# A change to a kernel

A Trainium2 kernel in raw Bass. Each change is traced through the code before it is run; then its result is given, and at the end why.

## The inputs

From the reference program:

~~~python
kernel_name = 'mk_seq_postln_d1_jaxref_r8_4c72c0'
~~~

The reference program's inputs, by name, type and shape:

~~~text
L0_attn_x: float32 [2, 2048, 128]
L0_attn_time_decay: float32 [128]
L0_attn_time_first: float32 [128]
L0_attn_w_tk: float32 [128, 128]
L0_attn_w_tv: float32 [128, 128]
L0_attn_w_tr: float32 [128, 128]
L0_attn_w_ck: float32 [128, 512]
L0_attn_w_cv: float32 [512, 128]
L0_attn_w_cr: float32 [128, 128]
L0_attn_ln1_g: float32 [128]
L0_attn_ln1_b: float32 [128]
L0_attn_ln2_g: float32 [128]
L0_attn_ln2_b: float32 [128]
L0_attn_mix_k: float32 [1, 1, 128]
L0_attn_mix_v: float32 [1, 1, 128]
L0_attn_mix_r: float32 [1, 1, 128]
L0_attn_cmix_k: float32 [1, 1, 128]
L0_attn_cmix_r: float32 [1, 1, 128]
L0_ffn_wg: float32 [128, 8]
L0_ffn_w1: float32 [8, 128, 512]
L0_ffn_b1: float32 [8, 512]
L0_ffn_w2: float32 [8, 512, 128]
L0_ffn_b2: float32 [8, 128]
~~~

## The kernel

This version passes the check below. Parts that the changes do not touch are left out, as marked.

~~~python
from contextlib import ExitStack
import concourse.bass as bass
from concourse import mybir
ALU = mybir.AluOpType
ACT = mybir.ActivationFunctionType
AX = mybir.AxisListType
F32 = mybir.dt.float32
BF16 = mybir.dt.bfloat16
U32 = mybir.dt.uint32
P = 128
LN_EPS = 1e-05
NEG_INF = -1e38
BIG = 3e38
W_, U_, G1, B1, G2, B2, MK, MV, MR, CK, CR = range(11)
NVEC = 11
def rwkv_moe_kernel(nc, x, time_decay, time_first, w_tk, w_tv, w_tr, w_ck, w_cv, w_cr,
                    ln1_g, ln1_b, ln2_g, ln2_b, mix_k, mix_v, mix_r, cmix_k, cmix_r,
                    wg, w1, b1, w2, b2, out):
    B, T, C = x.shape
    E, _, F = w1.shape
    N = B * T
    TILE = P
    CH = 512
    TPC = CH // TILE
    NCH = N // CH
    CPB = T // CH
    FB = F // P
    CAP = (N + E - 1) // E
# ... lines 29 to 41 stand in the diff
        def sem(name):
            return ctx.enter_context(nc.semaphore(name))
        def bank(name):
            return ctx.enter_context(nc.psum_tensor(name, [P, 512], F32))
# ... lines 46 to 52 stand in the diff
        wm_sb = sb("wm_sb", [P, 4, 2, C])
        wck_sb = sb("wck_sb", [P, F])
        wcv_sb = sb("wcv_sb", [P, FB, C])
        wg_sb = sb("wg_sb", [P, E])
        w1_sb = sb("w1_sb", [P, E, F])
        w2_sb = sb("w2_sb", [P, E, FB, C])
        b2_sb = sb("b2_sb", [P, E, C])
        ident = sb("ident", [P, P])
# ... lines 61 to 68 stand in the diff
        fill = sb("fill", [P, SPE, ROW])
        hT = sb("hT", [P, B, T + 1])
        h2T = sb("h2T", [P, B, T + 1])
        def two(name, shape, dt=F32):
            return [sb(f"{name}{i}", shape, dt) for i in range(2)]
        mv1, mv2, mv3 = two("mv1", [P, TPC, 2]), two("mv2", [P, TPC, 2]), two("mv3", [P, TPC, 2])
        st = two("st", [P, TPC, 6])
        lnw = sb("lnw", [P, 3, 2, 4, TPC])
        xn = two("xn", [P, TPC, C])
# ... lines 78 to 80 left out
        G = two("G", [P, CH])
        EF = two("EF", [P, 2, CH])
        LS = two("LS", [P, CH])
        AB = two("AB", [P, 2, CH])
        V = two("V", [P, CH])
        TH = two("TH", [P, CH])
        THR = two("THR", [P, CH])
        Y = two("Y", [P, CH])
        x1 = two("x1", [P, TPC, C])
        x2n = two("x2n", [P, TPC, C])
        cx = two("cx", [P, CH])
        rl = two("rl", [P, CH])
        kk = two("kk", [P, FB, CH])
        thc = two("thc", [P, TPC, C])
        z = two("z", [P, TPC, C])
        rows = two("rows", [P, TPC, ROW])
        drp = two("drp", [P, TPC, C])
        dsc = sb("dsc", [P, 3, TPC])
        x3T = sb("x3T", [P, CH])
        mx = sb("mx", [P, TPC])
        lg = sb("lg", [P, TPC, E])
        ex = sb("ex", [P, TPC, E])
        sm = sb("sm", [P, TPC])
        cand = sb("cand", [P, TPC, E])
        eidx = sb("eidx", [P, TPC])
        oh = sb("oh", [P, TPC, E], BF16)
        ohs = sb("ohs", [P, 2, E], BF16)
# ... lines 108 to 124 stand in the diff
            r0 r1 rexp rsum rgate rcand ridx oh rankmm ohs rloc8 rloc rkeep rslot rsub rsc sidx
            e_T e_x e_h e_g e_y e_yb e_z e_st e_mv e_norm e_tid""".split()
# ... lines 127 to 155 stand in the diff
            sp.dma_start(x_sb[:, 1], xf[1]).then_inc(x_in[1], 16)
# ... lines 157 to 166 stand in the diff
                sp.dma_start(w2_sb[:, e, :, :], w2[e].rearrange("(f p) c -> p f c", p=P)).then_inc(s("we_in"), 16)
            sp.dma_start(b2_sb[:, :, :], b2.partition_broadcast(P)).then_inc(s("we_in"), 16)
# ... lines 169 to 182 stand in the diff
        W_EXP = 16 * (1 + E + 1)
        @block.gpsimd
        def _(pool):
            g = nc.gpsimd
            g.memset(fill[:, :, :], 0.0).then_inc(s("fillset"), 1)
# ... lines 188 to 190 left out
            g.memset(tri[:, :], 1.0).then_inc(s("id0"), 1)
            g.memset(ones[:, :], 1.0).then_inc(s("cst"), 1)
            g.memset(mhalf[:, :], -0.5).then_inc(s("cst"), 1)
            pool.wait_ge(s("id0"), 2)
            g.affine_select(out=ident[:, :], in_=ident[:, :], compare_op=ALU.not_equal, fill=1.0, base=0,
# ... lines 196 to 204 stand in the diff
            step = [0]
            def link(ins):
# ... lines 207 to 216 stand in the diff
                    last = g.tensor_scalar(dst(j), src(j), w[:, 1, j:j + 1], w[:, 3, j:j + 1], ALU.mult, ALU.add)
                last.then_inc(done, 1)
            def ln1(c):
# ... lines 220 to 224 left out
            def x1s(c):
                p = c % 2
                pool.wait_ge(s("ln2_mv"), c + 1)
                if c >= 2:
                    pool.wait_ge(s("x2nT"), c - 1)
# ... lines 230 to 243 stand in the diff
                link(g.tensor_tensor(dsc[:, 1, :], dsc[:, 0, :], mhalf[:, :], ALU.pow))
                if c >= 2:
                    pool.wait_ge(dout[p], 16 * (c // 2))
                pool.wait_ge(s("x3"), c + 1)
                for j in range(TPC):
# ... lines 249 to 264 stand in the diff
                pool.wait_ge(s("e_tid"), e + 1)
                if e == 0:
                    pool.wait_ge(dout[0], 16 * NCH // 2)
                    pool.wait_ge(dout[1], 16 * NCH // 2)
                for j in range(SPE):
                    g.indirect_dma_start(out=out_rows, out_offset=bass.IndirectOffsetOnAxis(ap=tid[p][:, j:j + 1], axis=0),
# ... lines 271 to 287 stand in the diff
                if c == 0:
                    act.wait_ge(s("vcol"), 1)
                a.activation(hT[:, b, t:t + CH], ps_ta[:, :], ACT.Identity, scale=vcol[:, G1:G1 + 1],
# ... lines 291 to 313 stand in the diff
                a.activation(THR[p][:, :], ps_vr[:, :], ACT.Tanh, scale=0.5).then_inc(s("thr"), 1)
            def x1s(c):
                p = c % 2
                b, t = cols(c)
                act.wait_ge(s("x2nT"), c + 1)
                if c == 0:
                    act.wait_ge(s("hzero"), 2)
                a.activation(h2T[:, b, t:t + CH], ps_ta[:, :], ACT.Identity, scale=vcol[:, G2:G2 + 1],
                             bias=vcol[:, B2:B2 + 1]).then_inc(s("h2T"), 1)
                act.wait_ge(s("h2T"), c + 1)
                if c >= 2:
# ... lines 325 to 337 stand in the diff
                a.activation(thc[c % 2][:, :, :].rearrange("p j c -> p (j c)"), ps_cr[:, :], ACT.Tanh,
                             scale=0.5).then_inc(s("thc"), 1)
            def outs(c):
                act.wait_ge(s("x3T_mm"), c + 1)
                if c >= 1:
                    act.wait_ge(s("lgmm"), c)
                a.activation(x3T[:, :], ps_tb[:, :], ACT.Copy).then_inc(s("x3T"), 1)
# ... lines 345 to 352 stand in the diff
                if e >= 2:
                    act.wait_ge(s("e_h"), FB * (e - 1))
                a.activation(eT[p][:, :], [ps_ta, ps_tb][p][:, :], ACT.Copy).then_inc(s("e_x"), 1)
                if e >= 2:
# ... lines 357 to 363 stand in the diff
            v = nc.vector
            for b in range(B):
                v.memset(hT[:, b, 0:1], 0.0).then_inc(s("mset"), 1)
            for b in range(B):
                v.memset(h2T[:, b, 0:1], 0.0).then_inc(s("hzero"), 1)
            v.memset(ohs[:, 0, :], 0.0).then_inc(s("ohs"), 1)
            dve.wait_ge(s("vt"), 1)
            v.tensor_copy(vcol[:, :], ps_k[:, 0:NVEC + E * FB]).then_inc(s("vcol"), 1)
            dve.wait_ge(s("vcol"), 1)
            v.tensor_scalar(omix[:, :], vcol[:, MK:MK + 5], -1.0, 1.0, ALU.mult, ALU.add).then_inc(s("wmix"), 1)
            v.tensor_scalar(nuh[:, :], vcol[:, U_:U_ + 1], -0.5, None, ALU.mult).then_inc(s("wmix"), 1)
# ... lines 375 to 400 left out
            def mscan(c):
                p = c % 2
                carry(c, Mx, NEG_INF, s("m0"))
                dve.wait_ge(s("kmm"), c + 1)
                v.tensor_tensor_scan(Mx[p][:, 1:CH + 1], vcol[:, W_:W_ + 1].broadcast_to([P, CH]), ps_k[:, :],
                                     Mx[p][:, 0:1], ALU.add, ALU.max).then_inc(s("mscan"), 1)
                dve.wait_ge(s("mscan"), c + 1)
# ... lines 408 to 419 stand in the diff
                p = c % 2
# ... lines 421 to 437 stand in the diff
                v.tensor_tensor(Y[p][:, :], Ax[p][:, 0:CH], V[p][:, :], ALU.subtract).then_inc(s("df"), 1)
                dve.wait_ge(s("df"), c + 1)
                dve.wait_ge(s("th"), c + 1)
                v.scalar_tensor_tensor(Y[p][:, :], TH[p][:, :], 1.0, Y[p][:, :], ALU.add, ALU.mult)\
                    .then_inc(s("q"), 1)
                dve.wait_ge(s("q"), c + 1)
                v.scalar_tensor_tensor(Y[p][:, :], Y[p][:, :], 0.5, V[p][:, :], ALU.mult, ALU.add)\
                    .then_inc(s("y"), 1)
                dve.wait_ge(s("y"), c + 1)
                dve.wait_ge(s("thr"), c + 1)
                v.scalar_tensor_tensor(Y[p][:, :], THR[p][:, :], 1.0, Y[p][:, :], ALU.add, ALU.mult)\
                    .then_inc(s("ry"), 1)
            def x1s(c):
# ... lines 451 to 455 left out
                v.scalar_tensor_tensor(x1[p][:, :, :].rearrange("p j c -> p (j c)"), ps_tb[:, :], 0.5,
                                       x_sb[:, c].rearrange("p j c -> p (j c)"), ALU.mult, ALU.add)\
                    .then_inc(s("x1"), 1)
                dve.wait_ge(s("x1"), c + 1)
# ... lines 460 to 466 stand in the diff
                v.scalar_tensor_tensor(cx[p][:, :], h2T[:, b, t:t + CH], vcol[:, CK:CK + 1], cx[p][:, :],
# ... lines 468 to 478 stand in the diff
                dve.wait_ge(s("thc"), c + 1)
                if c >= 2:
                    dve.wait_ge(s("x3"), c - 1)
                zf = z[p][:, :, :].rearrange("p j c -> p (j c)")
                v.scalar_tensor_tensor(zf, thc[p][:, :, :].rearrange("p j c -> p (j c)"), 1.0, ps_cv[:, :],
                                       ALU.add, ALU.mult).then_inc(s("p2"), 1)
                dve.wait_ge(s("p2"), c + 1)
                dve.wait_ge(s("xx"), c + 1)
                v.scalar_tensor_tensor(zf, zf, 0.5, x_sb[:, c].rearrange("p j c -> p (j c)"),
                                       ALU.mult, ALU.add).then_inc(s("zz"), 1)
                dve.wait_ge(s("zz"), c + 1)
# ... lines 490 to 574 stand in the diff
                last.then_inc(done, 1)
            def mixed(dst, r, b, t, done):
# ... lines 577 to 632 stand in the diff
                    for f in range(FB):
# ... lines 634 to 650 stand in the diff
                ohf = oh[:, :, :].rearrange("p j e -> p (j e)")
                t_.matmul(ps_cr[:, R:2 * R], tri[:, :], ohf, start=True, stop=False)
                t_.matmul(ps_cr[:, R:2 * R].rearrange("p (j e) -> p j e", e=E), ones[:, :],
                          ohs[:, c % 2:c % 2 + 1, :].broadcast_to([P, TPC, E]), start=False, stop=False)
                for i in range(TPC - 1):
                    last = t_.matmul(ps_cr[:, R + (i + 1) * E:2 * R].rearrange("p (j e) -> p j e", e=E), ones[:, :],
# ... lines 657 to 664 stand in the diff
                pe.wait_ge(s("e_g"), FB * (e + 1))
# ... lines 666 to 690 stand in the diff
_INS = ['L0_attn_x', 'L0_attn_time_decay', 'L0_attn_time_first', 'L0_attn_w_tk', 'L0_attn_w_tv', 'L0_attn_w_tr',
        'L0_attn_w_ck', 'L0_attn_w_cv', 'L0_attn_w_cr', 'L0_attn_ln1_g', 'L0_attn_ln1_b', 'L0_attn_ln2_g',
# ... lines 693 to 712 left out
~~~

## The check

Each version is built for the chip and then run in the instruction-level simulator with its race detector on. The run must end, and the outputs must be finite and agree with the reference within bounds. A version can fail by a data race, a semaphore race, a deadlock, NaN or inf, wrong values, a read of memory that it has not written, or a refusal by the build. The simulator fills memory that was never written with NaN and refuses most reads of bytes that still belong to an earlier tile.

## Change 1, to the kernel above

~~~diff
--- before.py
+++ after.py
@@ -29,13 +29,12 @@
     SPE = CAP // TILE
     ROW = C + 2
     GATE, TOK = C, C + 1
-    TRASH = E * CAP
     assert C == P and CAP == CH and F == 4 * P
     xf = x.rearrange("b (k j p) c -> (b k) p j c", p=TILE, j=TPC)
     of = out.rearrange("b (k j p) c -> (b k) p j c", p=TILE, j=TPC)
     out_rows = out.rearrange("b t c -> (b t) c")
-    disp = nc.dram_tensor("disp", [TRASH + N, ROW], F32, kind="Internal").ap()
-    disp_t = disp[0:TRASH, :].rearrange("(e j p) r -> e p j r", p=TILE, j=SPE)
+    disp = nc.dram_tensor("disp", [E * CAP, ROW], F32, kind="Internal").ap()
+    disp_t = disp[:, :].rearrange("(e j p) r -> e p j r", p=TILE, j=SPE)
     with ExitStack() as ctx:
         def sb(name, shape, dt=F32):
             return ctx.enter_context(nc.sbuf_tensor(name, shape, dt))
@@ -46,7 +45,10 @@
         ps_k, ps_vr, ps_ta, ps_tb = bank("ps_k"), bank("ps_vr"), bank("ps_ta"), bank("ps_tb")
         ps_h = [bank("ps_h0"), bank("ps_h1")]
         ps_cv, ps_cr = bank("ps_cv"), bank("ps_cr")
-        x_sb = sb("x_sb", [P, NCH, TPC, C])
+        ps_e = [ps_h[0], ps_h[1], ps_k, ps_vr]
+        x_raw = sb("x_raw", [P, E * SPE * ROW])
+        x_sb = x_raw[:, 0:N // P * C].rearrange("p (k j c) -> p k j c", j=TPC, c=C)
+        er = x_raw[:, :].rearrange("p (e j r) -> p e j r", j=SPE, r=ROW)
         vrows = sb("vrows", [NVEC + E * FB, P])
         vcol = sb("vcol", [P, NVEC + E * FB])
         wt_sb = sb("wt_sb", [P, 4, C])
@@ -61,8 +63,7 @@
         tri = sb("tri", [P, P], BF16)
         ones = sb("ones", [P, P], BF16)
         mhalf = sb("mhalf", [P, TPC])
-        iota_e = sb("iota_e", [P, TPC, E])
-        iota_e8 = sb("iota_e8", [P, TPC, E])
+        iota_m = sb("iota_m", [P, TPC, E])
         tokf = sb("tokf", [P, NCH, TPC])
         omix = sb("omix", [P, 5])
         nuh = sb("nuh", [P, 1])
@@ -108,17 +109,17 @@
         ohr = sb("ohr", [P, E])
         loc8 = sb("loc8", [P, TPC, E])
         loc = sb("loc", [P, TPC])
-        keep = sb("keep", [P, TPC])
+        pen = sb("pen", [P, TPC])
         slot = sb("slot", [P, TPC])
         sidx = two("sidx", [P, TPC], U32)
-        er, eT = rows, V
+        eT = V
         tid = two("tid", [P, SPE], U32)
         S = {}
         def s(name):
             if name not in S:
                 S[name] = sem(name)
             return S[name]
-        names = """w_in we_in v_in vt vcol cst id0 fillset disp_fill out_drop wmix mset hzero
+        names = """tokc rst3 kkd kka relu0 relu1 eclamp e_rst w_in we_in v_in vt vcol cst id0 fillset disp_fill out_drop wmix mset hzero
             ln1_st ln1_mv ln_pool xn xnT hT kmm vmm rmm m0 mscan gdone efin efexp s0 sscan lns
             delta abin abexp th v_sb thr bv a0 ascan df q y ry ryT x1 ln2_st ln2_mv x2n x2nT h2T
             cx ck hmm relu kk crmm thc cvmm p2 zz ln3_st ln3_mv xx x3 drop x3T_mm x3T lgmm
@@ -127,29 +128,32 @@
         for n_ in names:
             s(n_)
         x_in = [sem(f"x_in{c}") for c in range(NCH)]
-        e_in = [sem(f"e_in{i}") for i in range(2)]
+        e_in = [sem(f"e_in{e}") for e in range(E)]
         scat = [sem(f"scat{i}") for i in range(2)]
         osc = [sem(f"osc{i}") for i in range(2)]
         dout = [sem(f"dout{i}") for i in range(2)]
-        STAGES = [("sscan", 2), ("y", 3), ("ln1", 0), ("x1", 3), ("kk", 4), ("delta", 2), ("out", 4),
-                  ("mscan", 1), ("route", 4)]
-        STEPS = NCH + max(l for _, l in STAGES)
+        AT = dict(ln1=0.30, kmm=0.50, m=0.95, s=1.25, vmm=1.40, d=1.62, y1=2.10, y2=2.35, x1=2.60, ck=3.20,
+                  cr=3.35, cv=3.50, z=3.85, n3=4.15, r1=4.45, r2=4.60)
+        ORDER = sorted((c + at, n, c) for n, (s_, at) in enumerate(AT.items()) for c in range(NCH))
+        STAGES = list(AT)
         def run(fns):
-            for i in range(STEPS):
-                for n_, lag in STAGES:
-                    if n_ in fns and 0 <= i - lag < NCH:
-                        fns[n_](i - lag)
+            for _, n, c in ORDER:
+                if STAGES[n] in fns:
+                    fns[STAGES[n]](c)
+        def before(stage, at, c):
+            here = (c + AT[at], STAGES.index(at))
+            return sum((k + AT[stage], STAGES.index(stage)) < here for k in range(NCH))
+        def freed(eng, at, c, *users):
+            for stage, read in users:
+                n = before(stage, at, c)
+                if n:
+                    eng.wait_ge(read, n)
         def cols(c):
             b, k = divmod(c, CPB)
             return b, k * CH + 1
         block = ctx.enter_context(nc.Block())
         @block.sync
         def _(sp):
-            for r, v_ in enumerate((time_decay, time_first, ln1_g, ln1_b, ln2_g, ln2_b)):
-                sp.dma_start(vrows[r:r + 1, :], v_.rearrange("(a c) -> a c", a=1)).then_inc(s("v_in"), 16)
-            for r, v_ in enumerate((mix_k, mix_v, mix_r, cmix_k, cmix_r)):
-                sp.dma_start(vrows[6 + r:7 + r, :], v_.rearrange("a b c -> (a b) c")).then_inc(s("v_in"), 16)
-            sp.dma_start(vrows[NVEC:, :], b1.rearrange("e (j p) -> (e j) p", p=P)).then_inc(s("v_in"), 16)
             sp.dma_start(x_sb[:, 0], xf[0]).then_inc(x_in[0], 16)
             for r, w_ in enumerate((w_tk, w_tv, w_tr, w_cr)):
                 sp.dma_start(wt_sb[:, r, :], w_).then_inc(s("w_in"), 16)
@@ -157,10 +161,11 @@
             sp.dma_start(wck_sb[:, :], w_ck).then_inc(s("w_in"), 16)
             sp.dma_start(wcv_sb[:, :, :], w_cv.rearrange("(f p) c -> p f c", p=P)).then_inc(s("w_in"), 16)
             sp.dma_start(wg_sb[:, :], wg).then_inc(s("w_in"), 16)
+            sp.dma_start(x_sb[:, 2], xf[2]).then_inc(x_in[2], 16)
             sp.wait_ge(s("fillset"), 2)
             for e in range(E):
                 sp.dma_start(disp_t[e], fill[:, :, :]).then_inc(s("disp_fill"), 16)
-            for c in range(2, NCH):
+            for c in range(3, NCH):
                 sp.dma_start(x_sb[:, c], xf[c]).then_inc(x_in[c], 16)
             sp.dma_start(w1_sb[:, :, :], w1.rearrange("e c f -> c e f")).then_inc(s("we_in"), 16)
             for e in range(E):
@@ -169,14 +174,10 @@
             for c in range(NCH):
                 sp.wait_ge(s("drop"), c + 1)
                 sp.dma_start(of[c], drp[c % 2][:, :, :]).then_inc(dout[c % 2], 16)
+            sp.wait_ge(scat[0], 16 * TPC * NCH // 2)
+            sp.wait_ge(scat[1], 16 * TPC * NCH // 2)
             for e in range(E):
-                if e == 0:
-                    sp.wait_ge(scat[0], 16 * TPC * NCH // 2)
-                    sp.wait_ge(scat[1], 16 * TPC * NCH // 2)
-                if e >= 2:
-                    sp.wait_ge(s("e_z"), e - 1)
-                    sp.wait_ge(s("e_tid"), e - 1)
-                sp.dma_start(er[e % 2][:, :, :], disp_t[e]).then_inc(e_in[e % 2], 16)
+                sp.dma_start(er[:, e], disp_t[e]).then_inc(e_in[e], 16)
             sp.wait_ge(dout[0], 16 * NCH // 2)
             sp.wait_ge(dout[1], 16 * NCH // 2)
         W_ATT = 16 * 7
@@ -196,9 +197,7 @@
                             pattern=[[-1, P]], channel_multiplier=1).then_inc(s("cst"), 1)
             g.affine_select(out=tri[:, :], in_=tri[:, :], compare_op=ALU.is_gt, fill=0.0, base=0,
                             pattern=[[1, P]], channel_multiplier=-1).then_inc(s("cst"), 1)
-            g.iota(iota_e[:, :, :], pattern=[[0, TPC], [1, E]], base=0, channel_multiplier=0,
-                   allow_small_or_imprecise_dtypes=True).then_inc(s("cst"), 1)
-            g.iota(iota_e8[:, :, :], pattern=[[0, TPC], [1, E]], base=E, channel_multiplier=0,
+            g.iota(iota_m[:, :, :], pattern=[[0, TPC], [1, E]], base=-E, channel_multiplier=0,
                    allow_small_or_imprecise_dtypes=True).then_inc(s("cst"), 1)
             g.iota(tokf[:, :, :], pattern=[[CH, NCH], [TILE, TPC]], base=0, channel_multiplier=1,
                    allow_small_or_imprecise_dtypes=True).then_inc(s("cst"), 1)
@@ -207,10 +206,16 @@
                 step[0] += 1
                 ins.then_inc(s("ln_pool"), 1)
                 pool.wait_ge(s("ln_pool"), step[0])
+            def rstd(w, mv, done=None):
+                link(g.tensor_scalar(w[:, 0, :], mv[:, :, 1], 1.0, LN_EPS, ALU.mult, ALU.add))
+                last = g.tensor_tensor(w[:, 1, :], w[:, 0, :], mhalf[:, :], ALU.pow)
+                if done is None:
+                    link(last)
+                else:
+                    last.then_inc(done, 1)
             def norm(k, p, mv, src, dst, done):
                 w = lnw[:, k, p]
-                link(g.tensor_scalar(w[:, 0, :], mv[:, :, 1], 1.0, LN_EPS, ALU.mult, ALU.add))
-                link(g.tensor_tensor(w[:, 1, :], w[:, 0, :], mhalf[:, :], ALU.pow))
+                rstd(w, mv)
                 link(g.tensor_tensor(w[:, 2, :], mv[:, :, 0], w[:, 1, :], ALU.mult))
                 link(g.tensor_scalar(w[:, 3, :], w[:, 2, :], -1.0, 0.0, ALU.mult, ALU.add))
                 for j in range(TPC):
@@ -230,14 +235,17 @@
                 norm(1, p, mv2[p], lambda j: x1[p][:, j, :], lambda j: x2n[p][:, j, :], s("x2n"))
                 pool.wait_ge(s("xn"), c + 1)
                 g.tensor_tensor(x_sb[:, c], x_sb[:, c], x1[p][:, :, :], ALU.add).then_inc(s("xx"), 1)
-            def outs(c):
-                p = c % 2
+            def zs(c):
                 pool.wait_ge(s("ln3_mv"), c + 1)
+                rstd(lnw[:, 2, c % 2], mv3[c % 2], s("rst3"))
+            def n3(c):
+                p = c % 2
+                w = lnw[:, 2, p]
+                pool.wait_ge(s("rst3"), c + 1)
                 if c >= 2:
                     pool.wait_ge(scat[p], 16 * TPC * (c // 2))
-                    pool.wait_ge(s("x3T_mm"), c - 1)
-                norm(2, p, mv3[p], lambda j: z[p][:, j, :], lambda j: rows[p][:, j, 0:C], s("x3"))
-                w = lnw[:, 2, p]
+                g.tensor_scalar(rows[p][:, :, TOK], tokf[:, c, :], 1.0, 0.0, ALU.mult, ALU.add)\
+                    .then_inc(s("tokc"), 1)
                 link(g.tensor_tensor(dsc[:, 0, :], w[:, 1, :], w[:, 1, :], ALU.mult))
                 link(g.tensor_tensor(dsc[:, 1, :], dsc[:, 0, :], mv3[p][:, :, 1], ALU.mult))
                 link(g.tensor_scalar(dsc[:, 0, :], dsc[:, 1, :], 1.0, LN_EPS, ALU.mult, ALU.add))
@@ -249,16 +257,18 @@
                     last = g.tensor_scalar(drp[p][:, j, :], rows[p][:, j, 0:C], dsc[:, 1, j:j + 1], 0.0,
                                            ALU.mult, ALU.add)
                 last.then_inc(s("drop"), 1)
-            def route(c):
+            def r2(c):
                 p = c % 2
                 if c == 0:
                     pool.wait_ge(s("disp_fill"), 16 * E)
-                pool.wait_ge(s("rgate"), 2 * c + 2)
+                pool.wait_ge(s("rgate"), c + 1)
+                pool.wait_ge(s("tokc"), c + 1)
                 pool.wait_ge(s("sidx"), c + 1)
                 for j in range(TPC):
                     g.indirect_dma_start(out=disp[:, :], out_offset=bass.IndirectOffsetOnAxis(ap=sidx[p][:, j:j + 1], axis=0),
-                                         in_=rows[p][:, j, :], in_offset=None).then_inc(scat[p], 16)
-            run({"ln1": ln1, "x1": x1s, "out": outs, "route": route})
+                                         in_=rows[p][:, j, :], in_offset=None, bounds_check=E * CAP - 1,
+                                         oob_is_err=False).then_inc(scat[p], 16)
+            run({"ln1": ln1, "x1": x1s, "z": zs, "n3": n3, "r2": r2})
             def send(e):
                 p = e % 2
                 pool.wait_ge(s("e_norm"), e + 1)
@@ -271,17 +281,21 @@
                                          in_=xn[p][:, j, :], in_offset=None, bounds_check=N - 1,
                                          oob_is_err=False).then_inc(osc[p], 16)
             for e in range(E):
-                p = e % 2
                 pool.wait_ge(s("e_mv"), e + 1)
-                if e >= 2:
-                    pool.wait_ge(osc[p], 16 * SPE * (e // 2))
-                norm(0, p, mv1[p], lambda j: z[p][:, j, :], lambda j: xn[p][:, j, :], s("e_norm"))
-                send(e)
+                rstd(lnw[:, 0, e % 2], mv1[e % 2], s("e_rst"))
+                if e >= 1:
+                    send(e - 1)
+            send(E - 1)
             pool.wait_ge(osc[0], 16 * SPE * E // 2)
             pool.wait_ge(osc[1], 16 * SPE * E // 2)
         @block.scalar
         def _(act):
             a = nc.scalar
+            for r, v_ in enumerate((time_decay, time_first, ln1_g, ln1_b, ln2_g, ln2_b)):
+                act.dma_start(vrows[r:r + 1, :], v_.rearrange("(a c) -> a c", a=1)).then_inc(s("v_in"), 16)
+            for r, v_ in enumerate((mix_k, mix_v, mix_r, cmix_k, cmix_r)):
+                act.dma_start(vrows[6 + r:7 + r, :], v_.rearrange("a b c -> (a b) c")).then_inc(s("v_in"), 16)
+            act.dma_start(vrows[NVEC:, :], b1.rearrange("e (j p) -> (e j) p", p=P)).then_inc(s("v_in"), 16)
             def ln1(c):
                 b, t = cols(c)
                 act.wait_ge(s("xnT"), c + 1)
@@ -291,23 +305,32 @@
                              bias=vcol[:, B1:B1 + 1]).then_inc(s("hT"), 1)
             def mscan(c):
                 p = c % 2
+                act.wait_ge(s("gdone"), c + 1)
+                if c >= 2:
+                    act.wait_ge(s("sscan"), c - 1)
+                a.activation(EF[p][:, 1, :], G[p][:, :], ACT.Exp, scale=-1.0)
                 act.wait_ge(s("efin"), c + 1)
-                a.activation(EF[p][:, 0, :], EF[p][:, 0, :], ACT.Exp)
-                a.activation(EF[p][:, 1, :], EF[p][:, 1, :], ACT.Exp, scale=-1.0).then_inc(s("efexp"), 1)
+                a.activation(EF[p][:, 0, :], EF[p][:, 0, :], ACT.Exp).then_inc(s("efexp"), 1)
             def sscan(c):
                 p = c % 2
                 act.wait_ge(s("sscan"), c + 1)
                 a.activation(LS[p][:, :], Sx[p][:, 0:CH], ACT.Ln).then_inc(s("lns"), 1)
             def delta(c):
                 p = c % 2
+                act.wait_ge(s("delta"), c + 1)
+                if c >= 2:
+                    act.wait_ge(s("ascan"), c - 1)
+                    act.wait_ge(s("q"), c - 1)
+                a.activation(AB[p][:, 1, :], LS[p][:, :], ACT.Exp, scale=-1.0)
+                act.wait_ge(s("abin"), c + 1)
+                a.activation(AB[p][:, 0, :], AB[p][:, 0, :], ACT.Exp).then_inc(s("abexp"), 1)
+                a.activation(TH[p][:, :], LS[p][:, :], ACT.Tanh, scale=0.5, bias=nuh[:, 0:1]).then_inc(s("th"), 1)
+            def vmm(c):
+                p = c % 2
                 act.wait_ge(s("vmm"), c + 1)
                 if c >= 2:
                     act.wait_ge(s("y"), c - 1)
                 a.activation(V[p][:, :], ps_vr[:, :], ACT.Copy).then_inc(s("v_sb"), 1)
-                act.wait_ge(s("abin"), c + 1)
-                a.activation(AB[p][:, 0, :], AB[p][:, 0, :], ACT.Exp)
-                a.activation(AB[p][:, 1, :], AB[p][:, 1, :], ACT.Exp, scale=-1.0).then_inc(s("abexp"), 1)
-                a.activation(TH[p][:, :], LS[p][:, :], ACT.Tanh, scale=0.5, bias=nuh[:, 0:1]).then_inc(s("th"), 1)
                 act.wait_ge(s("rmm"), c + 1)
                 if c >= 2:
                     act.wait_ge(s("ry"), c - 1)
@@ -325,13 +348,22 @@
                     act.wait_ge(s("hmm"), FB * (c - 1))
                 a.activation(cx[p][:, :], h2T[:, b, t - 1:t - 1 + CH], ACT.Copy,
                              scale=omix[:, 3:4]).then_inc(s("cx"), 1)
-            def kks(c):
-                for f in range(FB):
-                    n = FB * c + f
-                    act.wait_ge(s("hmm"), n + 1)
-                    if n >= 2:
-                        act.wait_ge(s("kk"), n - 1)
-                    a.activation(rl[n % 2][:, :], ps_h[n % 2][:, :], ACT.Relu).then_inc(s("relu"), 1)
+            def ck(c):
+                for i in range(FB // 2):
+                    n = FB // 2 * c + i
+                    act.wait_ge(s("hmm"), FB * c + 2 * i + 1)
+                    if n >= 1:
+                        act.wait_ge(s("kkd"), n)
+                    a.activation(rl[0][:, :], ps_h[0][:, :], ACT.Relu).then_inc(s("relu0"), 1)
+                    act.wait_ge(s("hmm"), FB * c + 2 * i + 2)
+                    if n >= 1:
+                        act.wait_ge(s("kka"), n)
+                    a.activation(rl[1][:, :], ps_h[1][:, :], ACT.Relu).then_inc(s("relu1"), 1)
+                    if i == 0 and c >= 2:
+                        act.wait_ge(s("cvmm"), c - 1)
+                    act.wait_ge(s("relu1"), n + 1)
+                    a.activation(kk[c % 2][:, 2 * i + 1, :], rl[1][:, :], ACT.Square).then_inc(s("kka"), 1)
+            def cr(c):
                 act.wait_ge(s("crmm"), c + 1)
                 if c >= 2:
                     act.wait_ge(s("p2"), c - 1)
@@ -345,8 +377,8 @@
             def route(c):
                 act.wait_ge(s("r1"), c + 1)
                 a.activation(ex[:, :, :], lg[:, :, :], ACT.Exp).then_inc(s("rexp"), 1)
-            run({"sscan": sscan, "ln1": ln1, "delta": delta, "kk": kks, "mscan": mscan, "out": outs,
-                 "x1": x1s, "route": route})
+            run({"ln1": ln1, "m": mscan, "s": sscan, "vmm": vmm, "d": delta, "x1": x1s, "ck": ck, "cr": cr,
+                 "n3": outs, "r1": route})
             for e in range(E):
                 p = e % 2
                 act.wait_ge(s("e_T"), e + 1)
@@ -357,7 +389,7 @@
                     act.wait_ge(s("e_y"), e - 1)
                 for f in range(FB):
                     act.wait_ge(s("e_h"), FB * e + f + 1)
-                    a.activation(kk[p][:, f, :], ps_h[f % 2][:, :], ACT.Gelu_apprx_tanh,
+                    a.activation(kk[p][:, f, :], ps_e[f][:, :], ACT.Gelu_apprx_tanh,
                                  bias=vcol[:, NVEC + e * FB + f:NVEC + e * FB + f + 1]).then_inc(s("e_g"), 1)
         @block.vector
         def _(dve):
@@ -408,12 +440,13 @@
                 v.scalar_tensor_tensor(G[p][:, :], Mx[p][:, 0:CH], vcol[:, W_:W_ + 1], ps_k[:, :],
                                        ALU.add, ALU.subtract).then_inc(s("gdone"), 1)
                 dve.wait_ge(s("gdone"), c + 1)
-                v.tensor_scalar(EF[p][:, 0, :], G[p][:, :], 0.0, None, ALU.min)
-                v.tensor_scalar(EF[p][:, 1, :], G[p][:, :], 0.0, None, ALU.max).then_inc(s("efin"), 1)
+                v.tensor_scalar(EF[p][:, 0, :], G[p][:, :], 0.0, None, ALU.min).then_inc(s("efin"), 1)
             def sscan(c):
                 p = c % 2
                 carry(c, Sx, 1.0, s("s0"))
                 dve.wait_ge(s("efexp"), c + 1)
+                v.tensor_scalar(EF[p][:, 1, :], EF[p][:, 1, :], 1.0, None, ALU.min).then_inc(s("eclamp"), 1)
+                dve.wait_ge(s("eclamp"), c + 1)
                 v.tensor_tensor_scan(Sx[p][:, 1:CH + 1], EF[p][:, 0, :], EF[p][:, 1, :], Sx[p][:, 0:1],
                                      ALU.mult, ALU.add).then_inc(s("sscan"), 1)
             def delta(c):
@@ -421,17 +454,19 @@
                 dve.wait_ge(s("lns"), c + 1)
                 v.tensor_tensor(LS[p][:, :], LS[p][:, :], G[p][:, :], ALU.add).then_inc(s("delta"), 1)
                 dve.wait_ge(s("delta"), c + 1)
-                v.tensor_scalar(AB[p][:, 0, :], LS[p][:, :], 0.0, None, ALU.min)
-                v.tensor_scalar(AB[p][:, 1, :], LS[p][:, :], 0.0, None, ALU.max).then_inc(s("abin"), 1)
+                v.tensor_scalar(AB[p][:, 0, :], LS[p][:, :], 0.0, None, ALU.min).then_inc(s("abin"), 1)
             def ys(c):
                 p = c % 2
                 carry(c, Ax, 0.0, s("a0"))
                 dve.wait_ge(s("abexp"), c + 1)
                 dve.wait_ge(s("v_sb"), c + 1)
-                v.tensor_tensor(AB[p][:, 1, :], AB[p][:, 1, :], V[p][:, :], ALU.mult).then_inc(s("bv"), 1)
+                v.scalar_tensor_tensor(AB[p][:, 1, :], AB[p][:, 1, :], 1.0, V[p][:, :], ALU.min, ALU.mult)\
+                    .then_inc(s("bv"), 1)
                 dve.wait_ge(s("bv"), c + 1)
                 v.tensor_tensor_scan(Ax[p][:, 1:CH + 1], AB[p][:, 0, :], AB[p][:, 1, :], Ax[p][:, 0:1],
                                      ALU.mult, ALU.add).then_inc(s("ascan"), 1)
+            def y2(c):
+                p = c % 2
                 dve.wait_ge(s("ascan"), c + 1)
                 if c >= 2:
                     dve.wait_ge(s("ryT"), c - 1)
@@ -460,7 +495,7 @@
                 if c >= 2:
                     dve.wait_ge(s("x2n"), c - 1)
                 stats(c, lambda j: x1[p][:, j, :], mv2[p], s("ln2_st"), s("ln2_mv"))
-            def kks(c):
+            def ck(c):
                 p = c % 2
                 b, t = cols(c)
                 dve.wait_ge(s("cx"), c + 1)
@@ -468,11 +503,10 @@
                                        ALU.mult, ALU.add).then_inc(s("ck"), 1)
                 if c >= 2:
                     dve.wait_ge(s("cvmm"), c - 1)
-                for f in range(FB):
-                    n = FB * c + f
-                    dve.wait_ge(s("relu"), n + 1)
-                    v.tensor_tensor(kk[p][:, f, :], ps_h[n % 2][:, :], rl[n % 2][:, :], ALU.mult)\
-                        .then_inc(s("kk"), 1)
+                for i in range(FB // 2):
+                    dve.wait_ge(s("relu0"), FB // 2 * c + i + 1)
+                    v.tensor_tensor(kk[p][:, 2 * i, :], ps_h[0][:, :], rl[0][:, :], ALU.mult)\
+                        .then_inc(s("kkd"), 1)
             def outs(c):
                 p = c % 2
                 dve.wait_ge(s("cvmm"), c + 1)
@@ -490,85 +524,98 @@
                 if c >= 2:
                     dve.wait_ge(s("drop"), c - 1)
                 stats(c, lambda j: z[p][:, j, :], mv3[p], s("ln3_st"), s("ln3_mv"))
-            def route(c):
+            def n3(c):
+                p = c % 2
+                dve.wait_ge(s("rst3"), c + 1)
+                if c >= 2:
+                    dve.wait_ge(scat[p], 16 * TPC * (c // 2))
+                    dve.wait_ge(s("drop"), c - 1)
+                for j in range(TPC):
+                    last = v.tensor_scalar(rows[p][:, j, 0:C], z[p][:, j, :], mv3[p][:, j, 0:1],
+                                           lnw[:, 2, p, 1, j:j + 1], ALU.subtract, ALU.mult)
+                last.then_inc(s("x3"), 1)
+            def wide(t):
+                return t.unsqueeze(2).broadcast_to([P, TPC, E])
+            def r1(c):
                 p = c % 2
                 lps = ps_cr[:, 0:TPC * E].rearrange("p (j e) -> p j e", e=E)
-                rps = ps_cr[:, TPC * E:2 * TPC * E].rearrange("p (j e) -> p j e", e=E)
-                def wide(t):
-                    return t.unsqueeze(2).broadcast_to([P, TPC, E])
                 dve.wait_ge(s("lgmm"), c + 1)
                 v.tensor_reduce(mx[:, :], lps, AX.X, ALU.max).then_inc(s("r0"), 1)
                 dve.wait_ge(s("r0"), c + 1)
                 v.tensor_tensor(lg[:, :, :], lps, wide(mx[:, :]), ALU.subtract).then_inc(s("r1"), 1)
                 dve.wait_ge(s("r1"), c + 1)
-                v.tensor_scalar(cand[:, :, :], lg[:, :, :], 0.0, -float(E), ALU.is_equal, ALU.mult)\
+                v.scalar_tensor_tensor(cand[:, :, :], lg[:, :, :], 0.0, iota_m[:, :, :], ALU.is_equal, ALU.mult)\
                     .then_inc(s("rcand"), 1)
-                dve.wait_ge(s("rcand"), 2 * c + 1)
-                v.tensor_tensor(cand[:, :, :], cand[:, :, :], iota_e8[:, :, :], ALU.add).then_inc(s("rcand"), 1)
-                dve.wait_ge(s("rcand"), 2 * c + 2)
+                dve.wait_ge(s("rcand"), c + 1)
                 v.tensor_reduce(eidx[:, :], cand[:, :, :], AX.X, ALU.min).then_inc(s("ridx"), 1)
                 dve.wait_ge(s("ridx"), c + 1)
-                v.tensor_tensor(oh[:, :, :], iota_e[:, :, :], wide(eidx[:, :]), ALU.is_equal).then_inc(s("oh"), 1)
+                v.tensor_tensor(oh[:, :, :], iota_m[:, :, :], wide(eidx[:, :]), ALU.is_equal).then_inc(s("oh"), 1)
+            def r2(c):
+                p = c % 2
+                rps = ps_cr[:, TPC * E:2 * TPC * E].rearrange("p (j e) -> p j e", e=E)
                 dve.wait_ge(s("rexp"), c + 1)
                 v.tensor_reduce(sm[:, :], ex[:, :, :], AX.X, ALU.add).then_inc(s("rsum"), 1)
-                dve.wait_ge(s("rsum"), c + 1)
-                dve.wait_ge(s("x3"), c + 1)
-                v.reciprocal(rows[p][:, :, GATE], sm[:, :]).then_inc(s("rgate"), 1)
-                v.tensor_copy(rows[p][:, :, TOK], tokf[:, c, :]).then_inc(s("rgate"), 1)
-                dve.wait_ge(s("oh"), c + 1)
-                v.tensor_reduce(ohr[:, :], oh[:, :, :].rearrange("p j e -> p e j"), AX.X, ALU.add)\
-                    .then_inc(s("rloc8"), 1)
-                dve.wait_ge(s("rloc8"), 2 * c + 1)
-                v.tensor_tensor(ohs[:, 1 - p, :], ohs[:, p, :], ohr[:, :], ALU.add).then_inc(s("ohs"), 1)
                 dve.wait_ge(s("rankmm"), c + 1)
                 v.tensor_tensor(loc8[:, :, :], rps, oh[:, :, :], ALU.mult).then_inc(s("rloc8"), 1)
-                dve.wait_ge(s("rloc8"), 2 * c + 2)
+                dve.wait_ge(s("rsum"), c + 1)
+                v.reciprocal(rows[p][:, :, GATE], sm[:, :]).then_inc(s("rgate"), 1)
+                dve.wait_ge(s("rloc8"), c + 1)
                 v.tensor_reduce(loc[:, :], loc8[:, :, :], AX.X, ALU.add).then_inc(s("rloc"), 1)
+                v.tensor_reduce(ohr[:, :], oh[:, :, :].rearrange("p j e -> p e j"), AX.X, ALU.add)\
+                    .then_inc(s("rsub"), 1)
                 dve.wait_ge(s("rloc"), c + 1)
-                v.tensor_scalar(keep[:, :], loc[:, :], float(CAP), None, ALU.is_lt).then_inc(s("rkeep"), 1)
-                v.scalar_tensor_tensor(slot[:, :], eidx[:, :], float(CAP), loc[:, :], ALU.mult, ALU.add)\
+                v.scalar_tensor_tensor(slot[:, :], eidx[:, :], float(CAP), loc[:, :], ALU.mult, ALU.add)
+                v.tensor_scalar(pen[:, :], loc[:, :], float(CAP), float(4 * N), ALU.is_ge, ALU.mult)\
                     .then_inc(s("rslot"), 1)
+                dve.wait_ge(s("rsub"), c + 1)
+                v.tensor_tensor(ohs[:, 1 - p, :], ohs[:, p, :], ohr[:, :], ALU.add).then_inc(s("ohs"), 1)
                 dve.wait_ge(s("rslot"), c + 1)
-                v.scalar_tensor_tensor(slot[:, :], slot[:, :], -float(TRASH), tokf[:, c, :], ALU.add, ALU.subtract)\
-                    .then_inc(s("rsub"), 1)
-                dve.wait_ge(s("rsub"), c + 1)
-                v.tensor_tensor(slot[:, :], slot[:, :], keep[:, :], ALU.mult).then_inc(s("rsc"), 1)
-                dve.wait_ge(s("rsc"), c + 1)
                 if c >= 2:
                     dve.wait_ge(scat[p], 16 * TPC * (c // 2))
-                v.scalar_tensor_tensor(sidx[p][:, :], slot[:, :], float(TRASH), tokf[:, c, :], ALU.add, ALU.add)\
+                v.scalar_tensor_tensor(sidx[p][:, :], slot[:, :], float(E * CAP), pen[:, :], ALU.add, ALU.add)\
                     .then_inc(s("sidx"), 1)
-            run({"sscan": sscan, "ln1": ln1, "delta": delta, "kk": kks, "mscan": mscan, "y": ys,
-                 "out": outs, "x1": x1s, "route": route})
+            run({"ln1": ln1, "m": mscan, "s": sscan, "d": delta, "y1": ys, "y2": y2, "x1": x1s, "ck": ck,
+                 "z": outs, "n3": n3, "r1": r1, "r2": r2})
+            def finish(e):
+                p = e % 2
+                dve.wait_ge(s("e_rst"), e + 1)
+                if e >= 2:
+                    dve.wait_ge(osc[p], 16 * SPE * (e // 2))
+                for j in range(SPE):
+                    last = v.tensor_scalar(xn[p][:, j, :], z[p][:, j, :], mv1[p][:, j, 0:1],
+                                           lnw[:, 0, p, 1, j:j + 1], ALU.subtract, ALU.mult)
+                last.then_inc(s("e_norm"), 1)
+            dve.wait_ge(s("we_in"), W_EXP)
+            dve.wait_ge(s("drop"), NCH)
             for e in range(E):
                 p = e % 2
-                dve.wait_ge(e_in[p], 16 * (e // 2 + 1))
+                dve.wait_ge(e_in[e], 16)
                 if e >= 2:
                     dve.wait_ge(osc[p], 16 * SPE * (e // 2))
-                v.tensor_copy(tid[p][:, :], er[p][:, :, TOK]).then_inc(s("e_tid"), 1)
-                if e == 0:
-                    dve.wait_ge(s("we_in"), W_EXP)
+                v.tensor_copy(tid[p][:, :], er[:, e, :, TOK]).then_inc(s("e_tid"), 1)
                 dve.wait_ge(s("e_y"), e + 1)
-                dve.wait_ge(s("drop") if e < 2 else s("e_norm"), NCH if e < 2 else e - 1)
+                if e >= 2:
+                    dve.wait_ge(s("e_norm"), e - 1)
                 yb = [ps_cv, ps_cr][p][:, :].rearrange("p (j c) -> p j c", c=C)
                 v.tensor_tensor(z[p][:, :, :], yb, b2_sb[:, e:e + 1, :].broadcast_to([P, SPE, C]), ALU.add)\
                     .then_inc(s("e_yb"), 1)
                 dve.wait_ge(s("e_yb"), e + 1)
                 for j in range(SPE):
-                    last = v.scalar_tensor_tensor(z[p][:, j, :], z[p][:, j, :], er[p][:, j, GATE:GATE + 1],
-                                                  er[p][:, j, 0:C], ALU.mult, ALU.add)
+                    last = v.scalar_tensor_tensor(z[p][:, j, :], z[p][:, j, :], er[:, e, j, GATE:GATE + 1],
+                                                  er[:, e, j, 0:C], ALU.mult, ALU.add)
                 last.then_inc(s("e_z"), 1)
                 dve.wait_ge(s("e_z"), e + 1)
                 stats(e, lambda j: z[p][:, j, :], mv1[p], s("e_st"), s("e_mv"))
+                if e >= 1:
+                    finish(e - 1)
+            finish(E - 1)
         @block.tensor
         def _(pe):
             t_ = nc.tensor
             NV = NVEC + E * FB
-            pe.wait_ge(s("cst"), 7)
+            pe.wait_ge(s("cst"), 6)
             pe.wait_ge(s("v_in"), 16 * 12)
             t_.transpose(ps_k[:, 0:NV], vrows[:, :], ident[0:NV, 0:NV]).then_inc(s("vt"), 1)
-            pe.wait_ge(s("wmix"), 10)
-            pe.wait_ge(s("mset"), B)
             def turn(dst, src, done):
                 for j in range(TPC):
                     last = t_.transpose(dst[:, j * TILE:(j + 1) * TILE], src(j), ident[:, :])
@@ -577,56 +624,57 @@
                 t_.matmul(dst[:, :], wm_sb[:, r, 0, :], hT[:, b, t:t + CH], start=True, stop=False)
                 t_.matmul(dst[:, :], wm_sb[:, r, 1, :], hT[:, b, t - 1:t - 1 + CH], start=False, stop=True)\
                     .then_inc(done, 1)
+            ta_users = (("ln1", s("hT")), ("x1", s("h2T")))
+            tb_users = (("y2", s("x1")), ("n3", s("x3T")))
             def ln1(c):
                 pe.wait_ge(s("xn"), c + 1)
-                if c >= 1:
-                    pe.wait_ge(s("hT"), c)
-                if c >= 4:
-                    pe.wait_ge(s("h2T"), c - 3)
+                freed(pe, "ln1", c, *ta_users)
                 turn(ps_ta, lambda j: xn[c % 2][:, j, :], s("xnT"))
-            def mscan(c):
+            def kmm(c):
                 b, t = cols(c)
+                if c == 0:
+                    pe.wait_ge(s("wmix"), 10)
+                    pe.wait_ge(s("mset"), B)
                 pe.wait_ge(s("hT"), c + 1)
                 if c >= 1:
                     pe.wait_ge(s("gdone"), c)
                 mixed(ps_k, 0, b, t, s("kmm"))
-            def delta(c):
+            def vmm(c):
                 b, t = cols(c)
                 if c >= 1:
                     pe.wait_ge(s("thr"), c)
                 mixed(ps_vr, 1, b, t, s("vmm"))
                 pe.wait_ge(s("v_sb"), c + 1)
                 mixed(ps_vr, 2, b, t, s("rmm"))
-            def ys(c):
+            def y2(c):
                 pe.wait_ge(s("ry"), c + 1)
-                if c >= 1:
-                    pe.wait_ge(s("x1"), c)
-                if c >= 2:
-                    pe.wait_ge(s("x3T"), c - 1)
+                freed(pe, "y2", c, *tb_users)
                 turn(ps_tb, lambda j: Y[c % 2][:, j * TILE:(j + 1) * TILE], s("ryT"))
             def x1s(c):
                 pe.wait_ge(s("x2n"), c + 1)
-                pe.wait_ge(s("hT"), min(c + 4, NCH))
+                freed(pe, "x1", c, *ta_users)
                 turn(ps_ta, lambda j: x2n[c % 2][:, j, :], s("x2nT"))
-            def kks(c):
-                p = c % 2
-                b, t = cols(c)
+            def ck(c):
                 pe.wait_ge(s("ck"), c + 1)
                 for f in range(FB):
-                    n = FB * c + f
-                    if n >= 2:
-                        pe.wait_ge(s("kk"), n - 1)
-                    t_.matmul(ps_h[n % 2][:, :], wck_sb[:, f * P:(f + 1) * P], cx[p][:, :], start=True, stop=True)\
+                    n = FB // 2 * c + f // 2
+                    if n >= 1:
+                        pe.wait_ge(s("relu1") if f % 2 else s("kkd"), n)
+                    t_.matmul(ps_h[f % 2][:, :], wck_sb[:, f * P:(f + 1) * P], cx[c % 2][:, :], start=True, stop=True)\
                         .then_inc(s("hmm"), 1)
-                if c >= 1:
-                    pe.wait_ge(s("rloc8"), 2 * c)
+            def cr(c):
+                b, t = cols(c)
+                freed(pe, "cr", c, ("n3", s("rloc8")))
                 for j in range(TPC):
                     o = ps_cr[:, j * C:(j + 1) * C]
                     a_ = t + j * TILE
                     t_.matmul(o, h2T[:, b, a_:a_ + TILE], wm_sb[:, 3, 0, :], start=True, stop=False)
                     last = t_.matmul(o, h2T[:, b, a_ - 1:a_ - 1 + TILE], wm_sb[:, 3, 1, :], start=False, stop=True)
                 last.then_inc(s("crmm"), 1)
-                pe.wait_ge(s("kk"), FB * (c + 1))
+            def cv(c):
+                p = c % 2
+                pe.wait_ge(s("kkd"), FB // 2 * (c + 1))
+                pe.wait_ge(s("kka"), FB // 2 * (c + 1))
                 if c >= 1:
                     pe.wait_ge(s("p2"), c)
                 for j in range(TPC):
@@ -634,17 +682,17 @@
                         last = t_.matmul(ps_cv[:, j * C:(j + 1) * C], kk[p][:, f, j * TILE:(j + 1) * TILE],
                                          wcv_sb[:, f, :], start=(f == 0), stop=(f == FB - 1))
                 last.then_inc(s("cvmm"), 1)
-            def outs(c):
+            def n3(c):
                 pe.wait_ge(s("x3"), c + 1)
-                pe.wait_ge(s("x1"), min(c + 2, NCH))
+                freed(pe, "n3", c, *tb_users)
                 turn(ps_tb, lambda j: rows[c % 2][:, j, 0:C], s("x3T_mm"))
                 pe.wait_ge(s("x3T"), c + 1)
-                pe.wait_ge(s("thc"), c + 1)
+                freed(pe, "n3", c, ("cr", s("thc")), ("n3", s("rloc8")))
                 for j in range(TPC):
                     last = t_.matmul(ps_cr[:, j * E:(j + 1) * E], x3T[:, j * TILE:(j + 1) * TILE], wg_sb[:, :],
                                      start=True, stop=True)
                 last.then_inc(s("lgmm"), 1)
-            def route(c):
+            def r1(c):
                 R = TPC * E
                 pe.wait_ge(s("oh"), c + 1)
                 pe.wait_ge(s("ohs"), c + 1)
@@ -657,8 +705,8 @@
                                      oh[:, i:i + 1, :].broadcast_to([P, TPC - 1 - i, E]),
                                      start=False, stop=(i == TPC - 2))
                 last.then_inc(s("rankmm"), 1)
-            run({"ln1": ln1, "delta": delta, "kk": kks, "mscan": mscan, "y": ys, "out": outs,
-                 "x1": x1s, "route": route})
+            run({"ln1": ln1, "kmm": kmm, "vmm": vmm, "y2": y2, "x1": x1s, "ck": ck, "cr": cr, "cv": cv,
+                 "n3": n3, "r1": r1})
             pe.wait_ge(s("we_in"), W_EXP)
             def second(e):
                 p = e % 2
@@ -666,25 +714,30 @@
                 if e >= 2:
                     pe.wait_ge(s("e_yb"), e - 1)
                 if e == 1:
-                    pe.wait_ge(s("rloc8"), 2 * NCH)
+                    pe.wait_ge(s("rloc8"), NCH)
                 for j in range(SPE):
                     for f in range(FB):
                         last = t_.matmul([ps_cv, ps_cr][p][:, j * C:(j + 1) * C], kk[p][:, f, j * TILE:(j + 1) * TILE],
                                          w2_sb[:, e, f, :], start=(f == 0), stop=(f == FB - 1))
                 last.then_inc(s("e_y"), 1)
+            def expand(e):
+                p = e % 2
+                pe.wait_ge(e_in[e], 16)
+                if e >= 2:
+                    pe.wait_ge(s("e_x"), e - 1)
+                turn([ps_ta, ps_tb][p], lambda j: er[:, e, j, 0:C], s("e_T"))
+            expand(0)
             for e in range(E):
                 p = e % 2
-                pe.wait_ge(e_in[p], 16 * (e // 2 + 1))
-                if e >= 2:
-                    pe.wait_ge(s("e_x"), e - 1)
-                turn([ps_ta, ps_tb][p], lambda j: er[p][:, j, 0:C], s("e_T"))
                 pe.wait_ge(s("e_x"), e + 1)
                 for f in range(FB):
                     n = FB * e + f
-                    if n >= 2:
-                        pe.wait_ge(s("e_g"), n - 1)
-                    t_.matmul(ps_h[f % 2][:, :], w1_sb[:, e, f * P:(f + 1) * P], eT[p][:, :], start=True, stop=True)\
+                    if n >= 4:
+                        pe.wait_ge(s("e_g"), n - 3)
+                    t_.matmul(ps_e[f][:, :], w1_sb[:, e, f * P:(f + 1) * P], eT[p][:, :], start=True, stop=True)\
                         .then_inc(s("e_h"), 1)
+                if e + 1 < E:
+                    expand(e + 1)
                 if e >= 1:
                     second(e - 1)
             second(E - 1)
~~~

### Trace

**Step 1. Diff, in order.**
- `disp` shrinks from `TRASH + N` to `E * CAP` rows. Overflow rows are now dropped by `bounds_check=E * CAP - 1`.
- `x_raw` holds both `x_sb` and `er`. `ps_e` names four banks for the expert phase.
- `iota_m` (base -E) replaces two iotas. `pen` replaces `keep`, and new semaphores appear. `e_in` becomes one per expert.
- `STAGES` with lags becomes the `AT` table, with `ORDER`, `before` and `freed`.
- sync: the `vrows` loads move to ACT, x chunk 2 moves earlier, and the expert loads lose their per-e waits.
- Pool: `rstd`, `zs`, `n3`, `r2`, and a shorter expert loop.
- ACT: Exp comes before the clamp. `vmm` is split off, and `ck` shares the squares with DVE.
- DVE: clamp after Exp, `y2`, `n3`, and routing split into `r1` and `r2`. `rloc8` is now incremented once per chunk.
- PE: `kmm`, `vmm`, `cr`, `cv`, `n3`, `r1`, with waits computed by `freed`. `expand` and the four-bank experts come last.

**Step 2. disp and routing values.** Can a slot go wrong? `cand` is `(lg == 0) * iota_m`, so the minimum is e - E for the first maximum, and `oh` compares with the same `iota_m`. The slot is (e - E)*CAP + loc, then + E*CAP + pen. For loc < CAP this gives e*CAP + loc, inside `disp`. For loc >= CAP it adds 4N, above `E * CAP - 1`, so the row is skipped with `oob_is_err=False`. The values hold.

**Step 3. x_raw aliasing.** Does an `er` load overwrite a live x chunk? sync first waits for both `scat` totals, `16 * TPC * NCH // 2`. Each scatter follows `sidx` and `rgate`, which come after `lgmm`, `x3` and `zz` of its chunk. `zz` is the last read of `x_sb`. Ordered.

**Step 4. Exp before the clamp.** Mx is seeded with -1e38, so at a batch start G is about -1e38 and `Exp(scale=-1.0)` can give inf. `ALU.min` with 1.0 then returns 1, which equals exp(-max(G,0)). The AB pair repeats this, with the min inside the `bv` instruction. The inf stays in a scratch buffer and does not reach an output. Whether the simulator objects to such an intermediate is not shown, so this remains a moderate worry.

**Step 5. EF and AB reuse.** ACT writes EF1(c) after `sscan >= c-1`, so the scan of c-2 has read it. It writes AB1 after `ascan >= c-1`, and TH after `q >= c-1`. These cover the two-slot reuse.

**Step 6. ck split.** PE waits `kkd >= n` before refilling ps_h[0] and `relu1 >= n` before ps_h[1]. The DVE product and the ACT Relu are the last readers of those banks respectively. `rl[1]` is rewritten after `kka >= n`. `cv` waits for both `kkd` and `kka` at `FB // 2 * (c + 1)`. The counts match two increments per chunk.

**Step 7. The new order on PE.** `run` sorts by c + AT. The late stages are cr 3.35, cv 3.50, n3 4.15, r1 4.45 and r2 4.60. PE's positions around chunks 0 and 1 are:
- cr(0) 3.35
- cv(0) 3.50
- n3(0) 4.15
- ck(1) 4.20
- cr(1) 4.35
- r1(0) 4.45
- cv(1) 4.50

So cr(1) is issued before r1(0).

**Step 8. What does cr(1) wait for?** The line is `freed(pe, "cr", c, ("n3", s("rloc8")))`. `before("n3", "cr", 1)` counts k with k + 4.15 below 4.35. k=0 qualifies and k=1 (5.15) does not. So n = 1 and PE runs `wait_ge(rloc8, 1)`. For cr(0), 4.15 is not below 3.35, so there is no wait.

**Step 9. Who raises rloc8 to 1?** In the new DVE code the only printed increment is in `r2`: `v.tensor_tensor(loc8[:, :, :], rps, oh[:, :, :], ALU.mult).then_inc(s("rloc8"), 1)`. The `ohr` reduction that used to raise it now raises `rsub`. Just before the `loc8` line stands `dve.wait_ge(s("rankmm"), c + 1)`. For chunk 0 this is rankmm >= 1.

**Step 10. Who raises rankmm?** PE's `r1`, by `last.then_inc(s("rankmm"), 1)`. r1(0) sits at 4.45, behind cr(1) at 4.35 in PE's own stream. The Trainium skill says each engine has its own instruction stream. Its tensor-engine account limits reordering to weight loads pulled ahead, with matmuls staying in program order. So r1(0) cannot pass the blocked wait of cr(1). The cycle is: PE at cr(1) waits for rloc8 from DVE r2(0), which waits for rankmm from PE r1(0), which stands after cr(1).

**Step 11. Could another increment break it?** The old kernel raised rloc8 twice per chunk, and its first raise needed only `oh`, not `rankmm`. That raise is gone. The omitted DVE spans lie in the setup and carry region and at the start of `x1s`, far from routing. Every stage the cycle needs is printed. For general c, n3(c-1) at c+3.15 precedes cr(c) at c+3.35, while r1(c-1) is at c+3.45, so the same knot recurs for every later c.

**Step 12. Is cr(1) actually reached?** Up to 4.35, PE needs ck(1) at 4.20, which waits for `ck >= 2` from DVE ck(1) at 4.20. DVE reaches that before r1(0) at 4.45 and r2(0) at 4.60. PE n3(0) at 4.15 waits for x3, x3T, thc(0) and x1 of chunk 1 (3.60), none at a later position. Hence PE arrives at cr(1) and stops there. DVE goes on to r2(0) and stops there.

**Step 13. Remaining places.** The tb users at n3 count y2(c+1) at c+3.35, whose x1 comes at c+3.60, before n3(c) at c+4.15, so that wait is satisfiable. In the expert phase, `e_g >= n-3` matches four banks. `finish(e-1)` follows `e_rst`, which Pool raises before its send. No earlier fault appears there.

**Step 14. Weighing.** The inf in scratch is uncertain, though it would come earlier in time if it were policed. The PE–DVE cycle is certain on every schedule, from chunk 1 on. The forecast is that the run stops with PE waiting on `rloc8` and DVE in r2(0).

Verdict before the run: it deadlocks (chance of passing: 4 in 100).

### Result

The version produced NaN or inf.

~~~text
NonfiniteError: dt.float32@G0_set:[[512, 128], [1, 512]]_acted has 128 nonfinite elements, 0.1953125%
~~~

## Trying a fix

Step 4 names it: `G0_set` is chunk 0's G, and 128 nonfinite elements are one column on 128 partitions, `Exp` of about 1e38. Both clamps, EF and AB, must precede Exp. Steps 7 to 10 name a hidden deadlock: cr(1) must follow r1(0), so cr moves past r2.

~~~diff
--- before.py
+++ after.py
@@ -134,5 +134,5 @@
         dout = [sem(f"dout{i}") for i in range(2)]
         AT = dict(ln1=0.30, kmm=0.50, m=0.95, s=1.25, vmm=1.40, d=1.62, y1=2.10, y2=2.35, x1=2.60, ck=3.20,
-                  cr=3.35, cv=3.50, z=3.85, n3=4.15, r1=4.45, r2=4.60)
+                  cr=3.65, cv=3.50, z=3.85, n3=4.15, r1=4.45, r2=4.60)
         ORDER = sorted((c + at, n, c) for n, (s_, at) in enumerate(AT.items()) for c in range(NCH))
         STAGES = list(AT)
@@ -306,9 +306,6 @@
             def mscan(c):
                 p = c % 2
-                act.wait_ge(s("gdone"), c + 1)
-                if c >= 2:
-                    act.wait_ge(s("sscan"), c - 1)
-                a.activation(EF[p][:, 1, :], G[p][:, :], ACT.Exp, scale=-1.0)
                 act.wait_ge(s("efin"), c + 1)
+                a.activation(EF[p][:, 1, :], EF[p][:, 1, :], ACT.Exp, scale=-1.0)
                 a.activation(EF[p][:, 0, :], EF[p][:, 0, :], ACT.Exp).then_inc(s("efexp"), 1)
             def sscan(c):
@@ -322,6 +319,6 @@
                     act.wait_ge(s("ascan"), c - 1)
                     act.wait_ge(s("q"), c - 1)
-                a.activation(AB[p][:, 1, :], LS[p][:, :], ACT.Exp, scale=-1.0)
                 act.wait_ge(s("abin"), c + 1)
+                a.activation(AB[p][:, 1, :], AB[p][:, 1, :], ACT.Exp, scale=-1.0)
                 a.activation(AB[p][:, 0, :], AB[p][:, 0, :], ACT.Exp).then_inc(s("abexp"), 1)
                 a.activation(TH[p][:, :], LS[p][:, :], ACT.Tanh, scale=0.5, bias=nuh[:, 0:1]).then_inc(s("th"), 1)
@@ -441,11 +438,10 @@
                                        ALU.add, ALU.subtract).then_inc(s("gdone"), 1)
                 dve.wait_ge(s("gdone"), c + 1)
-                v.tensor_scalar(EF[p][:, 0, :], G[p][:, :], 0.0, None, ALU.min).then_inc(s("efin"), 1)
+                v.tensor_scalar(EF[p][:, 0, :], G[p][:, :], 0.0, None, ALU.min)
+                v.tensor_scalar(EF[p][:, 1, :], G[p][:, :], 0.0, None, ALU.max).then_inc(s("efin"), 1)
             def sscan(c):
                 p = c % 2
                 carry(c, Sx, 1.0, s("s0"))
                 dve.wait_ge(s("efexp"), c + 1)
-                v.tensor_scalar(EF[p][:, 1, :], EF[p][:, 1, :], 1.0, None, ALU.min).then_inc(s("eclamp"), 1)
-                dve.wait_ge(s("eclamp"), c + 1)
                 v.tensor_tensor_scan(Sx[p][:, 1:CH + 1], EF[p][:, 0, :], EF[p][:, 1, :], Sx[p][:, 0:1],
                                      ALU.mult, ALU.add).then_inc(s("sscan"), 1)
@@ -455,5 +451,6 @@
                 v.tensor_tensor(LS[p][:, :], LS[p][:, :], G[p][:, :], ALU.add).then_inc(s("delta"), 1)
                 dve.wait_ge(s("delta"), c + 1)
-                v.tensor_scalar(AB[p][:, 0, :], LS[p][:, :], 0.0, None, ALU.min).then_inc(s("abin"), 1)
+                v.tensor_scalar(AB[p][:, 0, :], LS[p][:, :], 0.0, None, ALU.min)
+                v.tensor_scalar(AB[p][:, 1, :], LS[p][:, :], 0.0, None, ALU.max).then_inc(s("abin"), 1)
             def ys(c):
                 p = c % 2
~~~

Every Exp now sees an argument of at most 0, so no inf arises; `efin` and `abin` still rise once per chunk. With cr at 3.65, r1(c-1) and r2(c-1) precede cr(c), whose thc still precedes z(c) at 3.85, and `freed` gives the same counts. The main risk is a fault in the parts of the change that the early stop left unrun: a race over a reused buffer or the expert phase. Chance of passing: 77 in 100.

The patched version passed the check.

The run confirms that, with both clamps ahead of their Exp and `cr=3.65`, the check passes; no run tested the clamps or the `cr` move alone, and a chip was not used. This removes both the refused inf and the printed cycle. For the inf, a chip likely needed no change. The patch gives up running the Exp of `EF` and `AB` slot 1 ahead of its clamp, beside the DVE clamp of slot 0. In `bv`, `ALU.min` with 1.0 is now idle. "must precede Exp" is too strong: a bound on the argument small enough that Exp stays finite would also do.

## Why change 1 failed

The rule comes from the message: a nonfinite result of an activation is refused where it is written, so a later `ALU.min` cannot excuse it. The seed comes from `carry(c, Mx, NEG_INF, s("m0"))`; the body of `carry` is left out, but one nonfinite column on 128 partitions of `G0` fits a seed in column 0 of `Mx`. Likewise the AB pair meets the same size through `LS` plus `G`. Before the change `ALU.max` with 0.0 ran first, so with `scale=-1.0` the exponent was never positive.

On a chip, `ALU.min` of inf and 1.0 should give 1.0, so likely only the checker objects. Chip: not run.

The trace in hindsight. Step 4 reached the cause and let it go: "The inf stays in a scratch buffer and does not reach an output." It left open whether the simulator objects to an intermediate, and step 14 then ranked that worry below the deadlock. The quoted sentence holds, but it does not excuse the inf, and step 14's forecast of where the run stops was false. The overflow itself followed from the printed `NEG_INF = -1e38`. It also comes first through the waits: before cr(1), PE waits in y2(0) for `ry`, which DVE raises only after sscan(0) has waited for `efexp`.

The cycle of steps 7 to 12 recounts correctly from the printed lines, but the run stopped before it, so no run showed it. The old `STAGES` order avoided it: `route` of a chunk stood ahead of the next chunk's `kk`, which then held the ps_cr matmuls. The patched version lacks it too, since r1(0) at 4.45 and r2(0) at 4.60 now stand ahead of cr(1) at 4.65. That fault would hang a chip.

To carry over. When a clamp is moved from before an Exp to after it, put the sentinel seed (here -1e38) through the Exp by hand: this check refuses a nonfinite intermediate even where the next instruction clamps it. Where the waits, followed from one engine to another, put one certain fault ahead of another, rank that one first.
